# A change to a kernel

A Trainium2 kernel in raw Bass for eight cores. Each change is traced through the code before it is run; then its result is given, and at the end why.

## The inputs

From the reference program:

~~~python
kernel_name = 'mk_conv_seq_d2_conv_nchw256_258f44'
~~~

The reference program's inputs, by name, type and shape, before any split over the cores:

~~~text
x: float32 [4, 256, 64, 64]
L0_conv_theta_w: float32 [128, 256]
L0_conv_theta_b: float32 [128]
L0_conv_phi_w: float32 [128, 256]
L0_conv_phi_b: float32 [128]
L0_conv_g_w: float32 [128, 256]
L0_conv_g_b: float32 [128]
L0_conv_w_w: float32 [256, 128]
L0_conv_w_b: float32 [256]
L0_conv_gamma: float32 [256]
L0_conv_beta: float32 [256]
L1_conv_theta_w: float32 [32, 256]
L1_conv_theta_b: float32 [32]
L1_conv_phi_w: float32 [32, 256]
L1_conv_phi_b: float32 [32]
L1_conv_g_w: float32 [128, 256]
L1_conv_g_b: float32 [128]
L1_conv_out_w: float32 [256, 128]
L1_conv_out_b: float32 [256]
L1_conv_gamma: float32 [1]
~~~

## The kernel

This version passes the check below. Parts that the changes do not touch are left out, as marked.

~~~python
from contextlib import ExitStack
import concourse.bass as bass
from concourse import mybir
F32 = mybir.dt.float32
F32R = mybir.dt.float32r
ALU = mybir.AluOpType
ACT = mybir.ActivationFunctionType
AX = mybir.AxisListType
CORES = 8
P = 128
B, C, HW = 4, 256, 4096
W_IMG = 64
KT = C // P
CH = 512
NC = HW // CH
NP = B * NC
TL = CH // P
J = HW // 4
JC = J // P
NT = NC * B // CORES
D = C // 8
DV = C // 2
W1 = 2 * D + DV
PCH = CH // 4
NS = NT * TL
NE = NT * TL
AHEAD = 7
EARLY = 6
LAG = 2
PRING = 4
SLOTS = 2
BN_EPS = 1e-5
EXP_LN_SET = 6
XRING = 8
XTR = 6
X_LOADS = {20: 0, 22: 1, 24: 2, 26: 3, 27: 4, 28: 5, 30: 6, 31: 7}
X_SPLITS = {19: (0,), 21: (1,), 23: (2,), 27: (3,), 29: (4,), 30: (5,), 31: (6, 7)}
EARLY_CONSTS_FROM, LATE_CONSTS_FROM = 2, 16
FIRST_STAGE, STAGE_STEP = 1, 1
LEAD = 2
OWN_Y_EARLY = {30: 0, 31: 1}
LATE_SPLITS = 24
GPRING = 4
PROJECTED = "ttttttttgggggggg"
PROJECTIONS = [("tp" if kind == "t" else "g", PROJECTED[:i].count(kind)) for i, kind in enumerate(PROJECTED)]
WEIGHT_X_STEP = PROJECTIONS[PROJECTIONS.index(("tp", NC - 1)) + 1]
BANKS_P = 4
def shift_step(m):
    return TL * m + TL + 1 - AHEAD
def shift_of(s):
    return next((m for m in range(1, NT) if shift_step(m) == s), None)
W_GH, W_GL = 0, KT * DV
W_TA = W_GL + KT * DV
W_SET = W_TA + KT * P
XW = 2 * C + 2
SYMW = C + 2
GRAM_A, GRAM_B, GRAM_C = 0, 1, 2
S_VAR, S_RT, S_S, S_H, S_CW, S_D, S_FB, S_GB, S_BT, S_BG, S_RG, S_V, S_EPS, S_W = \
    0, 2, 4, 6, 8, 12, 14, 16, 18, 19, 20, 22, 24, 26
V_WB, V_GAM, V_BETA, V_BO, V_BTP, V_BG, V_G, V_BP, V_W = 0, 2, 4, 6, 8, 9, 10, 11, 12
SYM, TEE, KAY, ZEE, COV, STAGES = 0, 1, 2, 3, 4, 5
DVE_RESULTS = STAGES - 1
SIGNS = (1.0, 1.0, 1.0, -1.0, 1.0, -1.0 / B)
NX = len(SIGNS)
U_W = 2 * B + 1
COV_W = U_W + DV
ALL_W = COV_W + U_W + 2
def nonlocal_then_attention(nc, xT_in, x, wpT, wgtT, wtb, wwT, ww, w1T, woT, bgB, cols, eye, out):
    with ExitStack() as ctx:
        def sb(name, shape, dt=F32):
            return ctx.enter_context(nc.sbuf_tensor(name, shape, dt))
        def sem(name):
            return ctx.enter_context(nc.semaphore(name))
        with nc.sbuf_tensor("xl", [P, NC, 2, KT, CH], F32) as xl_t:
            pass
        with (nc.sbuf_tensor("expT", [P, PRING, 2, CH], F32) as expT,
              nc.sbuf_tensor("pT", [P, PRING, 2, 2, CH], F32R) as pT):
# ... lines 78 to 81 left out
        ident = sb("ident", [P, P])
# ... lines 83 to 90 left out
        hl = sb("hl", [P, 2, KT, SYMW])
        e_s, t1_s = sb("e", [P, KT, C]), sb("t1", [P, KT, DV])
        gb_s, k_s = sb("gb", [P, DV]), sb("k", [P, DV])
        st_s, z_s = sb("st", [P, DV + NX]), sb("z", [P, DV + NX + 1])
# ... lines 95 to 106 left out
        with (nc.sbuf_tensor("in_ring", [P, XRING, TL, C], F32) as xt_in,
              nc.sbuf_tensor("xT", [P, XTR, TL, XW], F32R) as xT_t):
# ... lines 109 to 114 left out
        oh, ol = sb("oh", [P, CH], F32R), sb("ol", [P, CH], F32R)
        ostage = sb("ostage", [P, KT, CH])
        y_t = sb("y", [P, NT, 2, CH], F32R)
        xadd = sb("xadd", [P, 2, KT, CH])
        nmax, den = sb("nmax", [P, 2, TL]), sb("den", [P, 2, TL])
        lnden, shift = sb("lnden", [P, TL]), sb("shift", [P, TL])
        shift_r, shift2 = sb("shift_r", [P, TL], F32R), sb("shift2", [P, TL, 2])
        psum = ctx.enter_context(nc.psum_tensor("psum", [P, 8, 512], F32))
        B_TP, B_STEP, B_O, B_Y = 4, 4, 6, 7
        def slot(e):
            o = 2 * (e % SLOTS)
            return psum[:, o:o + 2]
        def shift_bank(m):
            return psum[:, B_STEP] if m == 0 else psum[:, B_STEP + 1]
        xin = [sem(f"xin{i}") for i in range(XRING)]
        xin_first = [sem(f"xin_first{h}") for h in range(2)]
        consts, consts_late = sem("consts"), sem("consts_late")
        tr_hi, tr_lo = sem("tr_hi"), sem("tr_lo")
        ones_set, signs_set, biases_set = sem("ones_set"), sem("signs_set"), sem("biases_set")
        gram_mm, gram_hl, gram_ev = sem("gram_mm"), sem("gram_hl"), sem("gram_ev")
        mid_mm = sem("mid_mm")
        mid_ev = sem("mid_ev")
        bias_row_mm, bias_row_out, theta_mm, theta_out = sem("bias_row_mm"), sem("bias_row_out"), sem("theta_mm"), sem("theta_out")
        s_theta_mm, s_theta_out, z_out, z_cols = sem("s_theta_mm"), sem("s_theta_out"), sem("z_out"), sem("z_cols")
        own_mm, own_ev = sem("own_mm"), sem("own_ev")
        chain = sem("chain")
        var_mm = sem("var_mm")
        variance, root = sem("variance"), sem("root")
        d_ready, bias_mm, bias_ev = sem("d_ready"), sem("bias_mm"), sem("bias_ev")
        sw_ready, sww_ready = sem("sw_ready"), sem("sww_ready")
        w1_hi, w1_lo = sem("w1_hi"), sem("w1_lo")
# ... lines 146 to 155 left out
        th4 = [sem(f"th4_{i}") for i in range(NT)]
        phi_pool, phi_hi, phi_two, phi_lo = sem("phi_pool"), sem("phi_hi"), sem("phi_two"), sem("phi_lo")
        one_rows = sem("one_rows")
        g_mm, g_raw, g_bias = sem("g_mm"), sem("g_raw"), sem("g_bias")
        gt_mm, gt_hi, gt_lo = sem("gt_mm"), sem("gt_hi"), sem("gt_lo")
        e1_mm, mx, ex1, ln_done = sem("e1_mm"), sem("mx"), sem("ex1"), sem("ln_done")
        sh_all, sh_hi, sh_two = sem("sh_all"), sem("sh_hi"), sem("sh_two")
        sh_mm, sh_row = sem("sh_mm"), sem("sh_row")
        e2_mm, ex2, pt_hi, pt_lo = sem("e2_mm"), sem("ex2"), sem("pt_hi"), sem("pt_lo")
        pv_mm, o_hi, o_lo = sem("pv_mm"), sem("o_hi"), sem("o_lo")
        y_mm, y_ev, stored = sem("y_mm"), sem("y_ev"), [sem(f"stored{m}") for m in range(KT)]
        x_v = x.rearrange("(k p) n -> p k n", p=P)
        xT_v = xT_in.rearrange("b (c p t) k -> b c p t k", c=NC, p=P)
        out_v = out.rearrange("(k p) n -> p k n", p=P)
        def chunk_in(n):
            return 16 * (n // XRING + (n % XRING > 0))
        def half(h):
            return slice(h * TL // 2, (h + 1) * TL // 2)
        def xT_hi(n):
            return xT_t[:, n % XTR, :, 0:C]
        def xT_lo(n):
            return xT_t[:, n % XTR, :, C + 2:XW]
        def gram_bank(b, which):
            return psum[:, 2 + 3 * (b % 2) + which]
        def xs(p):
            return xs_t[:, p]
        def xl(p):
            return xl_t[:, p, 1]
        def smc(off, n=1, parts=P):
            return sm[0:parts, off:off + n]
        def wk(off, n):
            return wset[:, off:off + KT * n].rearrange("p (k n) -> p k n", k=KT)
        def bank(kind, p):
            return B_TP + PROJECTIONS.index((kind, p)) % BANKS_P
        def tp_bank(p):
            return bank("tp", p)
        def g_at(i):
            return PROJECTIONS[i][1] if 0 <= i < len(PROJECTIONS) and PROJECTIONS[i][0] == "g" else None
        def blocks_at(i):
            return [e for e in range(EARLY) if i == len(PROJECTIONS) - EARLY + e]
        def g_bank(p):
            return bank("g", p)
        def y_bank(t, m):
            return m if t == NT - 1 else B_Y
        def pooled(ap):
            return ap.rearrange("p (r i c j) -> p r c i j", i=2, j=2, c=W_IMG // 2)
        def pool_grid(ap):
            return ap.rearrange("p (r c) -> p r c", c=W_IMG // 2)
        early_consts = ((vc[:], cols), (wpT_s[:], wpT), (wtb_s[:], wtb), (ident[:], eye), (wgtT_s[:], wgtT), (bgB_s[:], bgB))
        late_consts = ((wwT_s[:], wwT), (ww_s[:, :, 0:DV], ww), (w1T_s[:], w1T), (wo_s[:], woT))
        def stages_at(n):
            return [(b, stage) for b in range(B) for stage in range(STAGES) if NC * (b + 1) + FIRST_STAGE + STAGE_STEP * stage == n]
        def own_bank(t):
            return psum[:, (4, 2, 3, 5)[t]]
        covu_flat = covu[:].rearrange("p s c -> p (s c)")
        def u_at(b):
            return covu[:, :, 2 * b:2 * b + 3]
        block = ctx.enter_context(nc.Block())
        @block.sync
        def _(sp):
            for n in range(NP):
                b, c = divmod(n, NC)
                if n >= XRING:
                    sp.wait_ge(tr_lo, n - XRING + 2)
                if n == 0:
                    for h in range(2):
                        sp.dma_start(xt_in[:, 0, half(h)], xT_v[0, 0][:, half(h)]).then_inc(xin_first[h], 16)
                else:
                    sp.dma_start(xt_in[:, n % XRING], xT_v[b, c]).then_inc(xin[n % XRING], 16)
                if 0 <= n - EARLY_CONSTS_FROM < len(early_consts):
                    sp.dma_start(*early_consts[n - EARLY_CONSTS_FROM]).then_inc(consts, 16)
                if 0 <= n - LATE_CONSTS_FROM < len(late_consts):
                    sp.dma_start(*late_consts[n - LATE_CONSTS_FROM]).then_inc(consts_late, 16)
                if n in X_LOADS:
                    p = X_LOADS[n]
                    sp.dma_start(xl(p), x_v[:, :, p * CH:(p + 1) * CH]).then_inc(xst[p], 16)
            for m in range(NT):
                sp.wait_ge(th_hi, m + 1)
                sp.dma_start(theta4[2 * D:3 * D, m].bitcast(F32), theta4[0:D, m].bitcast(F32)).then_inc(th4[m], 16)
            def load_xadd(t):
                sp.dma_start(xadd[:, t % 2], x_v[:, :, t * CH:(t + 1) * CH]).then_inc(xadd_in[t % 2], 16)
            load_xadd(0)
            load_xadd(1)
            for t in range(NT):
                for m in range(KT):
                    sp.wait_ge(y_ev, KT * t + m + 1)
                    sp.dma_start(out_v[:, m, t * CH:(t + 1) * CH], ostage[:, m]).then_inc(stored[m], 16)
                if t + 2 < NT:
                    load_xadd(t + 2)
            for m in range(KT):
                sp.wait_ge(stored[m], 16 * NT)
        @block.gpsimd
        def _(pool):
            nc.gpsimd.memset(xT_t[:, :, :, C:C + 2].bitcast(F32), 1.0).then_inc(ones_set, 1)
            nc.gpsimd.memset(smc(S_EPS), BN_EPS)
            for i, sign in enumerate(SIGNS):
                nc.gpsimd.memset(signs[:, i:i + 1], sign)
                ins = nc.gpsimd.memset(theta_bias[:, i:i + 1], sign if i % 3 else 0.0)
            nc.gpsimd.memset(offs[:], 0.0).then_inc(signs_set, 1)
            pool.wait_ge(signs_set, 1)
            pool.wait_ge(consts, 16 * len(early_consts))
            nc.gpsimd.tensor_copy(z_s[:, DV + NX:DV + NX + 1], wtb_s[:, C:C + 1])
            nc.gpsimd.tensor_scalar(theta_bias[:], theta_bias[:], wtb_s[:, C:C + 1], None, ALU.mult).then_inc(biases_set, 1)
            pool.wait_ge(biases_set, 1)
            for b in range(B):
                pool.wait_ge(s_theta_out, b + 1)
                nc.gpsimd.tensor_tensor(z_s[:, DV:DV + NX], st_s[:, DV:DV + NX], theta_bias[:], ALU.add).then_inc(z_cols, 1)
            pool.wait_ge(gram_mm, NP)
            pool.wait_ge(tr_lo, NP + 1)
            pool.wait_ge(z_cols, B)
            nc.gpsimd.memset(phi4[3 * D:3 * D + 2].bitcast(F32), 1.0).then_inc(one_rows, 1)
            pool.wait_ge(one_rows, 1)
            def keys_out(p):
                part = slice(p * PCH, (p + 1) * PCH)
                pool.wait_ge(phi_hi, p + 1)
                nc.gpsimd.tensor_scalar(phi4[0:D, part], phib[D:2 * D, p % 2], 1.0, 1.0, ALU.mult, ALU.mult).then_inc(phi_two, 1)
                pool.wait_ge(phi_two, p + 1)
                nc.gpsimd.tensor_tensor(phi4[2 * D:3 * D, part], phib[D:2 * D, p % 2], phi4[D:2 * D, part], ALU.subtract).then_inc(phi_lo, 1)
                pool.wait_ge(phi_lo, p + 1)
            for p in range(NC):
                keys_out(p)
            def probs_hi(s):
                pool.wait_ge(ex2, 2 * (s + 1))
                if s >= PRING:
                    pool.wait_ge(pv_mm, s - PRING + 1)
                nc.gpsimd.tensor_scalar(pT[:, s % PRING, 0], expT[:, s % PRING], 1.0, 1.0, ALU.mult, ALU.mult).then_inc(pt_hi, 1)
            for s in range(NS):
                probs_hi(s)
        @block.scalar
        def _(act):
            def gram_out(b):
                act.wait_ge(gram_mm, NC * (b + 1))
                if b >= 2:
                    act.wait_ge(mid_ev, DVE_RESULTS * (b - 2) + 1)
                for m in range(KT):
                    ins = nc.scalar.activation(hl[:, b % 2, m], gram_bank(b, (GRAM_A, GRAM_B)[m])[:, 0:SYMW], ACT.Copy, scale=1.0 / HW)
                ins.then_inc(gram_hl, 1)
            def image_out(b, stage):
                if stage == SYM:
                    act.wait_ge(bias_row_mm, b + 1)
                    nc.scalar.copy(gb_s[:], psum[:, 1, C:C + P]).then_inc(bias_row_out, 1)
                elif stage == TEE:
                    act.wait_ge(theta_mm, b + 1)
                    nc.scalar.copy(r_s[:, :, 0:DV], psum[:, 0, 0:C].rearrange("p (k n) -> p k n", k=KT)).then_inc(theta_out, 1)
                elif stage == KAY:
                    act.wait_ge(s_theta_mm, b + 1)
                    if b >= 1:
                        act.wait_ge(z_cols, b)
                    nc.scalar.copy(st_s[:], psum[:, 0, C:C + P + NX]).then_inc(s_theta_out, 1)
                elif stage == ZEE:
                    act.wait_ge(mid_mm, STAGES * b + ZEE + 1)
                    nc.scalar.copy(z_s[:, 0:DV], psum[:, 1, 0:DV]).then_inc(z_out, 1)
            def own_v_out():
                act.wait_ge(own_mm, 1)
                nc.scalar.copy(vt_hi[:], psum[:, 1, 0:C].rearrange("p (k n) -> p k n", k=KT)).then_inc(vt_high, 1)
                nc.scalar.copy(v_s[:], psum[:, 1, C:2 * C]).then_inc(own_ev, 1)
            def own_a_out():
                act.wait_ge(own_mm, 2)
                nc.scalar.copy(a_s[:], psum[:, 1].rearrange("p (k n) -> p k n", k=KT)).then_inc(own_ev, 1)
            def own_y_hi(t):
                act.wait_ge(vx_mm, t + 1)
                nc.scalar.copy(y_t[:, t, 0], own_bank(t)).then_inc(vx_hi, 1)
            def split_hi(p):
                act.wait_ge(xst[p], 16)
                nc.scalar.copy(xs(p)[:, 0], xl(p)).then_inc(xs_hi, 1)
            for n in range(NP):
                if n == 0:
                    for h in range(2):
                        act.wait_ge(xin_first[h], 16)
                        nc.scalar.copy(xT_hi(0)[:, half(h)], xt_in[:, 0, half(h)]).then_inc(tr_hi, 1)
                    continue
                act.wait_ge(xin[n % XRING], chunk_in(n))
                if n >= XTR:
                    act.wait_ge(gram_mm, n - XTR + 1)
                nc.scalar.copy(xT_hi(n), xt_in[:, n % XRING]).then_inc(tr_hi, 1)
                if n % NC == FIRST_STAGE and n > NC:
                    gram_out(n // NC - 1)
                for b, stage in stages_at(n - LEAD):
                    image_out(b, stage)
                    if (b, stage) == (0, COV):
                        own_v_out()
                    if (b, stage) == (1, COV):
                        own_a_out()
                if n == LATE_SPLITS:
                    act.wait_ge(consts_late, 16 * len(late_consts))
                    nc.scalar.copy(w1_parts[:, :, 0:2 * D], w1T_s[:, :, DV:W1]).then_inc(w1_hi, 1)
                for p in X_SPLITS.get(n, ()):
                    split_hi(p)
# ... lines 344 to 355 left out
            act.wait_ge(wy_mm, 1)
            nc.scalar.copy(wy_parts[:, 0:2 * D], psum[:, 1, 448:448 + 2 * D]).then_inc(wy_hi, 1)
            def weight_tp_hi():
                act.wait_ge(w_sum, 1)
                nc.scalar.copy(wk(W_TA, P)[:, :, 0:2 * D], w32[:, :, DV:W1]).then_inc(w_hi, 1)
            def weight_g_hi():
                act.wait_ge(w_sum, 2)
                nc.scalar.copy(wk(W_GH, DV), w32[:, :, 0:DV]).then_inc(w_hi, 1)
            def scaled_w():
                for m in range(KT):
                    ins = nc.scalar.activation(sww_s[:, m], ww_s[:, m, 0:DV], ACT.Copy, scale=smc(S_S + m))
                ins.then_inc(sww_ready, 1)
            def theta_hi(p):
                act.wait_ge(th_mm, p + 1)
                if p == 0:
                    act.wait_ge(bias_ev, 1)
                nc.scalar.activation(theta4[0:D, p], psum[0:D, tp_bank(p)], ACT.Identity, bias=smc(S_BT, 1, D)).then_inc(th_hi, 1)
            def phi_hi_out(p):
                act.wait_ge(phi_pool, p + 1)
                if p >= 2:
                    act.wait_ge(phi_lo, p - 1)
                for place in (phib[D:2 * D, p % 2], phi4[D:2 * D, p * PCH:(p + 1) * PCH]):
                    ins = nc.scalar.activation(place, phip[D:2 * D, p % 2], ACT.Identity, bias=sm[D:2 * D, S_BT:S_BT + 1])
                ins.then_inc(phi_hi, 1)
            def bias_g(p):
                act.wait_ge(g_raw, p + 1)
                if p == 0:
                    act.wait_ge(bias_ev, 2)
                if p >= GPRING:
                    act.wait_ge(gt_mm, p - GPRING + 1)
                nc.scalar.activation(gpool[:, p % GPRING], graw[:, p % 2], ACT.Identity, bias=smc(S_BG)).then_inc(g_bias, 1)
            def turned_g_hi(p):
                act.wait_ge(gt_mm, p + 1)
                nc.scalar.copy(gT[:, 0, p], psum[:, g_bank(p), 0:P]).then_inc(gt_hi, 1)
            def exponent1(e):
                m, r = divmod(e, TL)
                act.wait_ge(mx, e + 1)
                if r == 0 and m >= 2:
                    act.wait_ge(ln_done, m - 1)
                nc.scalar.activation(slot(e), slot(e), ACT.Exp, bias=nmax[:, m % 2, r:r + 1],
                                     accum_out=den[:, m % 2, r:r + 1]).then_inc(ex1, 1)
                if r == TL - 1:
                    act.wait_ge(ex1, e + 1)
                    if m >= 1:
                        act.wait_ge(sh_all, m)
                    nc.scalar.activation(lnden[:], den[:, m % 2], ACT.Ln).then_inc(ln_done, 1)
            def shift_row(m):
                act.wait_ge(sh_mm, m + 1)
                nc.scalar.copy(theta4[3 * D:3 * D + 2, m], shift_bank(m)[0:2]).then_inc(sh_row, 1)
            def exponent2(s):
                if s >= PRING:
                    act.wait_ge(pt_lo, s - PRING + 1)
                for jj in range(2):
                    act.wait_ge(e2_mm, 2 * s + jj + 1)
                    nc.scalar.activation(expT[:, s % PRING, jj], psum[:, B_STEP + jj], ACT.Exp).then_inc(ex2, 1)
            def attn_hi(t):
                act.wait_ge(pv_mm, TL * (t + 1))
                if t >= 1:
                    act.wait_ge(y_mm, KT * t)
                nc.scalar.copy(oh[:], psum[:, B_O]).then_inc(o_hi, 1)
            def weight_x_hi():
                act.wait_ge(wx_mm, 1)
                nc.scalar.copy(wxh[:], psum[:, 2, 0:C]).then_inc(wx_hi, 1)
            for i, (kind, p) in enumerate(PROJECTIONS):
                if kind == "tp" and p < NT:
                    theta_hi(p)
                if i >= 1 and PROJECTIONS[i - 1][0] == "tp":
                    phi_hi_out(PROJECTIONS[i - 1][1])
                if kind == "tp":
# ... lines 425 to 428 left out
                    if p == NT:
                        scaled_w()
                else:
                    bias_g(p)
                if (kind, p) == WEIGHT_X_STEP:
# ... lines 434 to 443 left out
            for s in range(NS + LAG + 1):
                t, q = divmod(s - LAG, TL)
                if q == 0 and 1 <= t <= NT:
                    attn_hi(t - 1)
                if s < NS:
                    exponent2(s)
                if s + AHEAD - 1 < NE:
                    exponent1(s + AHEAD - 1)
                if shift_of(s) is not None:
                    shift_row(shift_of(s))
        @block.tensor
        def _(pe):
            def split_product(o, wh, wl, vh, vl, start, stop):
                nc.tensor.matmul(o, wh, vh, start=start, stop=False)
                nc.tensor.matmul(o, wl, vh, start=False, stop=False)
                return nc.tensor.matmul(o, wh, vl, start=False, stop=stop)
            def gram(n):
                b, c = divmod(n, NC)
                if n > 0:
                    pe.wait_ge(tr_lo, n + 2)
                else:
                    pe.wait_ge(ones_set, 1)
                if c == 0 and b >= 2:
                    pe.wait_ge(gram_ev, b - 1)
                for t in range(TL):
                    if n == 0 and t % (TL // 2) == 0:
                        pe.wait_ge(tr_lo, t // (TL // 2) + 1)
                    first, last = c == 0 and t == 0, c == NC - 1 and t == TL - 1
                    own = xT_t[:, n % XTR, t]
                    low = own[:, C + 2:XW]
                    nc.tensor.matmul(gram_bank(b, GRAM_C)[:, 0:SYMW], own[:, 0:P], own[:, 0:SYMW], start=first, stop=last)
                    nc.tensor.matmul(gram_bank(b, GRAM_A)[:, 0:SYMW], low[:, 0:P], own[:, 0:SYMW], start=first, stop=False)
                    nc.tensor.matmul(gram_bank(b, GRAM_B)[:, 0:SYMW], low[:, P:2 * P], own[:, 0:SYMW], start=first, stop=last)
                    ins = nc.tensor.matmul(gram_bank(b, GRAM_A)[:, SYMW:SYMW + P + 2], own[:, P:2 * P], own[:, P:SYMW], start=False, stop=last)
                ins.then_inc(gram_mm, 1)
            def image_product(b, stage):
                if stage == SYM:
                    pe.wait_ge(gram_hl, b + 1)
                    if b >= 1:
                        pe.wait_ge(mid_ev, DVE_RESULTS * b)
                    for m, k in ((0, 0), (0, 1), (1, 1)):
                        nc.tensor.transpose(psum[:, 0, m * C + k * P:m * C + (k + 1) * P], hl[:, b % 2, k, m * P:(m + 1) * P], ident[:])
                    pe.wait_ge(gram_ev, b + 1)
                    nc.tensor.transpose(psum[:, 0, C:C + P], s1[:, b % 2, 0, P:2 * P], ident[:]).then_inc(mid_mm, 1)
                    if b == 1:
                        pe.wait_ge(vt_parts, 1)
                    if 1 <= b <= 2:
                        pe.wait_ge(own_ev, b)
                    for k in range(KT):
                        nc.tensor.matmul(psum[:, 1, C:C + P], s1[:, b % 2, k, C:C + 1].to_broadcast([P, P]), wgtT_s[:, k, 0:DV],
                                         start=(k == 0), stop=False)
                    nc.tensor.matmul(psum[:, 1, C:C + P], ident[:], bgB_s[:], start=False, stop=True).then_inc(bias_row_mm, 1)
                elif stage == TEE:
                    pe.wait_ge(bias_row_out, b + 1)
                    pe.wait_ge(mid_ev, DVE_RESULTS * b + 1)
                    for m in range(KT):
                        for k in range(KT):
                            ins = nc.tensor.matmul(psum[:, 1, m * P:(m + 1) * P], e_s[:, k, m * P:(m + 1) * P], wgtT_s[:, k, 0:DV],
                                                   start=(k == 0), stop=(k == KT - 1))
                    ins.then_inc(mid_mm, 1)
                    for m in range(KT):
                        for k in range(KT):
                            ins = nc.tensor.matmul(psum[:, 0, m * P:(m + 1) * P], e_s[:, k, m * P:(m + 1) * P], wgtT_s[:, k, DV:C],
                                                   start=(k == 0), stop=(k == KT - 1))
                    ins.then_inc(theta_mm, 1)
                elif stage == KAY:
                    pe.wait_ge(mid_ev, DVE_RESULTS * b + 2)
                    for k in range(KT):
                        ins = nc.tensor.matmul(psum[:, 1, 3 * P:4 * P], wpT_s[:, k], t1_s[:, k], start=(k == 0), stop=(k == KT - 1))
                    ins.then_inc(mid_mm, 1)
                    pe.wait_ge(theta_out, b + 1)
                    for k in range(KT):
                        ins = nc.tensor.matmul(psum[:, 0, C:C + P + NX], wgtT_s[:, k, DV:C], r_s[:, k], start=(k == 0), stop=(k == KT - 1))
                    ins.then_inc(s_theta_mm, 1)
                elif stage == ZEE:
                    pe.wait_ge(s_theta_out, b + 1)
                    pe.wait_ge(mid_ev, DVE_RESULTS * b + 3)
                    nc.tensor.matmul(psum[:, 1, 0:P], st_s[:, 0:DV], k_s[:], start=True, stop=True).then_inc(mid_mm, 1)
                else:
                    pe.wait_ge(z_cols, b + 1)
                    pe.wait_ge(z_out, b + 1)
                    if b == 0:
                        pe.wait_ge(biases_set, 1)
                    nc.tensor.matmul(psum[:, 0, 0:P + NX + 1], k_s[:], z_s[:], start=True, stop=True).then_inc(mid_mm, 1)
            def own_v():
                for m in range(KT):
                    nc.tensor.matmul(psum[:, 1, m * P:(m + 1) * P], wtb_s[:, m * P:(m + 1) * P], k_s[:], start=True, stop=True)
                nc.tensor.matmul(psum[:, 1, C:2 * C], k_s[:], wtb_s[:, 0:C], start=True, stop=True).then_inc(own_mm, 1)
            def own_a():
                pe.wait_ge(consts_late, 16 * len(late_consts))
                for m in range(KT):
                    ins = nc.tensor.matmul(psum[:, 1, m * C:(m + 1) * C], wwT_s[:, m * P:(m + 1) * P], v_s[:], start=True, stop=True)
                ins.then_inc(own_mm, 1)
            def own_y(t):
                pe.wait_ge(xs_lo, t + 1)
                pe.wait_ge(vt_parts, 1)
                for k in range(KT):
                    ins = split_product(own_bank(t), vt_hi[:, k], vt_lo[:, k], xs(t)[:, 0, k], xs(t)[:, 1, k], k == 0, k == KT - 1)
                ins.then_inc(vx_mm, 1)
            for n in range(NP):
                gram(n)
                for b, stage in stages_at(n):
                    image_product(b, stage)
                    if (b, stage) == (0, COV):
                        own_v()
                    if (b, stage) == (1, COV):
                        own_a()
                if n in OWN_Y_EARLY:
                    own_y(OWN_Y_EARLY[n])
            def project_first(p, k):
                if p == 0 and k == 0:
                    pe.wait_ge(w1_lo, 1)
                if p <= 1 and k == 0:
                    pe.wait_ge(vx_lo, 1 if p == 0 else NT)
                w = w1_parts[:, k]
                split_product(psum[0:2 * D, tp_bank(p)], w[:, 0:2 * D], w[:, 2 * D:4 * D], xs(p)[:, 0, k], xs(p)[:, 1, k], k == 0, False)
# ... lines 560 to 571 left out
            for m in range(KT):
                ins = nc.tensor.matmul(psum[:, 0, m * C:m * C + ALL_W], wwT_s[:, m * P:(m + 1) * P], covu_flat[:, 0:ALL_W],
                                       start=True, stop=True)
            ins.then_inc(var_mm, 1)
            for part in first_parts:
                project_first(*part)
            def weight_product(at, cols):
                for m in range(KT):
                    for k in range(KT):
                        ins = nc.tensor.matmul(psum[:, at, m * W1 + cols.start:m * W1 + cols.stop], a_s[:, k, m * P:(m + 1) * P],
                                               sw1_s[:, k, cols], start=(k == 0), stop=(k == KT - 1))
                ins.then_inc(w_mm, 1)
# ... lines 584 to 594 left out
            def bias_g_product():
                for k in range(KT):
                    ins = nc.tensor.matmul(psum[:, 1, P:P + 1], w1T_s[:, k, 0:DV], smc(S_D + k), start=(k == 0), stop=(k == KT - 1))
                ins.then_inc(bias_mm, 1)
            def project_second(p):
                if p == 0:
                    pe.wait_ge(wy_lo, 1)
                split_product(psum[0:2 * D, tp_bank(p)], wy_parts[:, 0:2 * D], wy_parts[:, 2 * D:4 * D], y_t[:, p, 0], y_t[:, p, 1],
                              False, True).then_inc(th_mm, 1)
            def project_theta(p):
                pe.wait_ge(xs_lo, p + 1)
                if p == NT:
                    pe.wait_ge(w_lo, 1)
                x_p = xs(p)
                for k in range(KT):
                    w = wk(W_TA, P)[:, k]
                    ins = split_product(psum[0:2 * D, tp_bank(p)], w[:, 0:2 * D], w[:, 2 * D:4 * D], x_p[:, 0, k], x_p[:, 1, k],
                                        k == 0, k == KT - 1)
                ins.then_inc(th_mm, 1)
            def project_g(p):
                if p == 0:
                    pe.wait_ge(w_lo, 2)
                pe.wait_ge(xs_lo, p + 1)
                x_p = xs(p)
                for k in range(KT):
                    ins = split_product(psum[:, g_bank(p)], wk(W_GH, DV)[:, k], wk(W_GL, DV)[:, k], x_p[:, 0, k], x_p[:, 1, k],
                                        k == 0, k == KT - 1)
                ins.then_inc(g_mm, 1)
            def turn_g(p):
                pe.wait_ge(g_bias, p + 1)
                nc.tensor.transpose(psum[:, g_bank(p), 0:P], gpool[:, p % GPRING], ident[:]).then_inc(gt_mm, 1)
            def weight_x_product():
                pe.wait_ge(sww_ready, 1)
                for k in range(KT):
                    ins = nc.tensor.transpose(psum[:, 2, k * P:(k + 1) * P], sww_s[:, k], ident[:])
                ins.then_inc(wx_mm, 1)
            def energies1(e):
                m, r = divmod(e, TL)
                if r == 0:
                    pe.wait_ge(th4[m], 16)
# ... lines 635 to 645 left out
            def turn_shift(m):
                pe.wait_ge(sh_two, m + 1)
                if m == 0:
                    pe.wait_ge(gt_lo, PROJECTIONS[-BANKS_P][1] + 1)
                else:
                    pe.wait_ge(ex2, 2 * (shift_step(m) + 1))
                for r in range(TL):
                    ins = nc.tensor.transpose(shift_bank(m)[0:2, r * P:(r + 1) * P], shift2[:, r], ident[:])
                ins.then_inc(sh_mm, 1)
            def energies2(s):
# ... lines 656 to 661 left out
                for jj in range(2):
# ... lines 663 to 666 left out
                    nc.tensor.matmul(psum[:, B_STEP + jj], phi4[0:3 * D + 2, (2 * q + jj) * P:(2 * q + jj + 1) * P],
                                     theta4[0:3 * D + 2, t], start=True, stop=True).then_inc(e2_mm, 1)
            def attend(s):
                t, q = divmod(s, TL)
# ... lines 671 to 681 left out
            def x1_part(t, m):
                if t == 0 and m == 0:
                    pe.wait_ge(wx_lo, 1)
                    pe.wait_ge(gt_lo, NC)
                if t == NT - 1:
                    pe.wait_ge(ex1, NE)
                    pe.wait_ge(sh_row, NT)
                elif KT * t + m >= 1:
                    pe.wait_ge(y_ev, KT * t + m)
                part = slice(m * P, (m + 1) * P)
                split_product(psum[:, y_bank(t, m)], wxh[:, part], wxl[:, part], y_t[:, t, 0], y_t[:, t, 1], True, False)
            def convolve(t, m):
                pe.wait_ge(o_lo, t + 1)
                if t == 0 and m == 0:
                    pe.wait_ge(wo_done, 1)
                split_product(psum[:, y_bank(t, m)], woh[:, m * P:(m + 1) * P], wol[:, m * P:(m + 1) * P], oh[:], ol[:],
                              False, True).then_inc(y_mm, 1)
            for i, (kind, p) in enumerate(PROJECTIONS):
                if i >= BANKS_P:
# ... lines 701 to 726 left out
            for s in range(NS + LAG + 2):
                t, q = divmod(s - LAG, TL)
                if s < NS:
                    energies2(s)
                if s + AHEAD < NE:
                    energies1(s + AHEAD)
                if s == 0:
                    x1_part(0, 0)
                if q == 0 and 2 <= t < NT:
                    x1_part(t - 1, 0)
                if s == NS - 2:
# ... lines 738 to 741 left out
                if shift_of(s) is not None:
                    turn_shift(shift_of(s))
                if q == 0 and 1 <= t <= NT:
                    convolve(t - 1, 0)
                if q == 1 and 1 <= t <= NT:
                    if t < NT:
                        x1_part(t - 1, 1)
                    convolve(t - 1, 1)
        @block.vector
        def _(dve):
            tt, ts, stt, cp = nc.vector.tensor_tensor, nc.vector.tensor_scalar, nc.vector.scalar_tensor_tensor, nc.vector.tensor_copy
            steps = [0]
            def then(ins):
                steps[0] += 1
                ins.then_inc(chain, 1)
                dve.wait_ge(chain, steps[0])
            def gram_sum(b):
                dve.wait_ge(gram_hl, b + 1)
                s, low = s1[:, b % 2], hl[:, b % 2]
                stt(s[:, 0], gram_bank(b, GRAM_C)[:, 0:SYMW], 1.0 / HW, low[:, 0], ALU.mult, ALU.add)
                stt(s[:, 1, P:SYMW], gram_bank(b, GRAM_A)[:, SYMW:SYMW + P + 2], 1.0 / HW, low[:, 1, P:SYMW], ALU.mult, ALU.add)
                cp(s[:, 1, 0:P], low[:, 1, 0:P]).then_inc(gram_ev, 1)
                if b == 0:
                    dve.wait_ge(signs_set, 1)
                dve.wait_ge(gram_ev, b + 1)
                for k in range(KT):
                    ts(r_s[:, k, DV:DV + NX], signs[:], s[:, k, C:C + 1], None, ALU.mult)
            def image_result(b, stage):
# ... lines 770 to 773 left out
                if stage == SYM:
                    ins = tt(e_s[:], psum[:, 0].rearrange("p (k n) -> p k n", k=KT), s1[:, b % 2, :, 0:C], ALU.add)
                elif stage == TEE:
                    for m in range(KT):
                        ins = stt(t1_s[:, m], bgB_s[:], mean[:, m], psum[:, 1, m * P:(m + 1) * P], ALU.mult, ALU.add)
                elif stage == KAY:
                    dve.wait_ge(bias_row_out, b + 1)
                    ins = stt(k_s[:], gb_s[:], vc[:, V_BP:V_BP + 1], psum[:, 1, 3 * P:4 * P], ALU.mult, ALU.add)
                else:
                    columns = psum[:, 0, P:P + NX].rearrange("p (s c) -> p s c", s=2)
                    if b == 0:
                        cp(covu[:, 1, U_W:U_W + 2], psum[:, 0, P + 1:P + NX + 1:NX - 1])
                        then(tt(u_at(0), columns, offs[:], ALU.add))
                        ins = cp(covu[:, 0, U_W:COV_W], psum[:, 0, 0:P])
                    else:
                        tt(u_at(b), columns, offs[:], ALU.add).then_inc(chain, 1)
                        steps[0] += 1
                        ins = tt(covu[:, 0, U_W:COV_W], psum[:, 0, 0:P], covu[:, 0, U_W:COV_W], ALU.add)
                ins.then_inc(mid_ev, 1)
                if stage == COV and b == 0:
                    ts(minus_own[:], covu[:, :, 2], -1.0, None, ALU.mult)
                    then(ts(offs[:, :, 1:3], covu[:, :, 1:3], -1.0, None, ALU.mult))
                    then(nc.vector.memset(covu[:, :, 1], 0.0))
                elif stage == COV and b < B - 1:
                    dve.wait_ge(chain, steps[0])
                    then(tt(offs[:, :, 2], covu[:, :, 2 * b + 2], minus_own[:], ALU.add))
            def own_v_lo():
                dve.wait_ge(vt_high, 1)
                dve.wait_ge(own_ev, 1)
                tt(vt_lo[:], psum[:, 1, 0:C].rearrange("p (k n) -> p k n", k=KT), vt_hi[:], ALU.subtract).then_inc(vt_parts, 1)
            def split_x(p):
                dve.wait_ge(xs_hi, p + 1)
                tt(xs(p)[:, 1], xl(p), xs(p)[:, 0], ALU.subtract).then_inc(xs_lo, 1)
            for n in range(NP):
                b, c = divmod(n, NC)
                if n == 0:
                    for h in range(2):
                        dve.wait_ge(tr_hi, h + 1)
                        tt(xT_lo(0)[:, half(h)], xt_in[:, 0, half(h)], xT_hi(0)[:, half(h)], ALU.subtract).then_inc(tr_lo, 1)
                    continue
                dve.wait_ge(tr_hi, n + 2)
                tt(xT_lo(n), xt_in[:, n % XRING], xT_hi(n), ALU.subtract).then_inc(tr_lo, 1)
                if b >= 1 and c == FIRST_STAGE:
                    gram_sum(b - 1)
                for done, stage in stages_at(n - LEAD):
                    image_result(done, stage)
                    if (done, stage) == (0, COV):
                        own_v_lo()
                if n == LATE_SPLITS:
                    dve.wait_ge(consts_late, 16 * len(late_consts))
                    then(ts(gwo[:], wo_s[:], vc[:, V_G:V_G + 1], None, ALU.mult))
                    then(cp(woh[:], gwo[:]))
                    tt(wol[:], gwo[:], woh[:], ALU.subtract).then_inc(wo_done, 1)
                    dve.wait_ge(w1_hi, 1)
                    tt(w1_parts[:, :, 2 * D:4 * D], w1T_s[:, :, DV:W1], w1_parts[:, :, 0:2 * D], ALU.subtract).then_inc(w1_lo, 1)
                for p in X_SPLITS.get(n, ()):
                    split_x(p)
            def own_y_lo(t):
                dve.wait_ge(vx_hi, t + 1)
                tt(y_t[:, t, 1], own_bank(t), y_t[:, t, 0], ALU.subtract).then_inc(vx_lo, 1)
            own_y_lo(0)
            gram_sum(B - 1)
# ... lines 836 to 855 left out
            then(ins)
            then(tt(smc(S_D, KT), cw[:, :, 1], cw[:, :, 0], ALU.subtract))
            then(stt(smc(S_D, KT), products[:, :, U_W - 1], -1.0 / B, smc(S_D, KT), ALU.mult, ALU.add))
            dve.wait_ge(root, 1)
            then(nc.vector.reciprocal(r, smc(S_RT, KT)))
            tt(smc(S_RG, KT), r, vc[:, V_GAM:V_GAM + KT], ALU.mult)
            then(stt(h, r, -0.5, r, ALU.mult, ALU.mult))
            then(tt(h, h, v, ALU.mult))
            then(stt(r, h, 1.5, smc(S_RG, KT), ALU.add, ALU.mult))
            for cols in (slice(DV, W1), slice(0, DV)):
# ... lines 866 to 868 left out
            dve.wait_ge(wy_hi, 1)
            tt(wy_parts[:, 2 * D:4 * D], psum[:, 1, 448:448 + 2 * D], wy_parts[:, 0:2 * D], ALU.subtract).then_inc(wy_lo, 1)
            then(tt(smc(S_D, KT), smc(S_D, KT), smc(S_S, KT), ALU.mult))
            tt(smc(S_D, KT), smc(S_D, KT), vc[:, V_BETA:V_BETA + KT], ALU.add).then_inc(d_ready, 1)
            dve.wait_ge(bias_mm, 1)
            ts(smc(S_BT, 1, 2 * D), psum[0:2 * D, 0, 500:501], vc[0:2 * D, V_BTP:V_BTP + 1], None, ALU.add).then_inc(bias_ev, 1)
            def weight_sum(i, cols):
                dve.wait_ge(w_mm, i + 1)
                o = psum[:, 2 + i, 0:KT * W1].rearrange("p (k n) -> p k n", k=KT)
                tt(w32[:, :, cols], o[:, :, cols], w1T_s[:, :, cols], ALU.add).then_inc(w_sum, 1)
            def weight_tp_lo():
                dve.wait_ge(w_hi, 1)
                tt(wk(W_TA, P)[:, :, 2 * D:4 * D], w32[:, :, DV:W1], wk(W_TA, P)[:, :, 0:2 * D], ALU.subtract).then_inc(w_lo, 1)
            def weight_g_lo():
                dve.wait_ge(w_hi, 2)
                tt(wk(W_GL, DV), w32[:, :, 0:DV], wk(W_GH, DV), ALU.subtract).then_inc(w_lo, 1)
                dve.wait_ge(bias_mm, 2)
                ts(smc(S_BG), psum[:, 1, P:P + 1], vc[:, V_BG:V_BG + 1], None, ALU.add).then_inc(bias_ev, 1)
            def output_bias():
                then(ts(smc(S_GB, KT), vc[:, V_BO:V_BO + KT], vc[:, V_G:V_G + 1], None, ALU.mult))
                tt(smc(S_FB, KT), smc(S_D, KT), smc(S_GB, KT), ALU.add)
            def weight_x_lo():
                dve.wait_ge(wx_hi, 1)
                tt(wxl[:], psum[:, 2, 0:C], wxh[:], ALU.subtract).then_inc(wx_lo, 1)
            def y_out(t, m):
                dve.wait_ge(y_mm, KT * t + m + 1)
                dve.wait_ge(xadd_in[t % 2], 16 * (t // 2 + 1))
                if t >= 1:
                    dve.wait_ge(stored[m], 16 * t)
                stt(ostage[:, m], psum[:, y_bank(t, m)], smc(S_FB + m), xadd[:, t % 2, m], ALU.add, ALU.add).then_inc(y_ev, 1)
            def theta_lo(p):
                dve.wait_ge(th_hi, p + 1)
                stt(theta4[D:2 * D, p], psum[0:D, tp_bank(p)], smc(S_BT, 1, D), theta4[0:D, p], ALU.add, ALU.subtract).then_inc(th_lo, 1)
            def pool_phi(p):
                dve.wait_ge(th_mm, p + 1)
                if p >= 2:
                    dve.wait_ge(phi_hi, p - 1)
                nc.vector.tensor_reduce(pool_grid(phip[D:2 * D, p % 2]), pooled(psum[D:2 * D, tp_bank(p)]), AX.XY, ALU.max).then_inc(phi_pool, 1)
            def pool_g(p):
                dve.wait_ge(g_mm, p + 1)
                if p >= 2:
                    dve.wait_ge(g_bias, p - 1)
                nc.vector.tensor_reduce(pool_grid(graw[:, p % 2]), pooled(psum[:, g_bank(p)]), AX.XY, ALU.max).then_inc(g_raw, 1)
            def split_g(p):
                dve.wait_ge(gt_hi, p + 1)
                tt(gT[:, 1, p], psum[:, g_bank(p), 0:P], gT[:, 0, p], ALU.subtract).then_inc(gt_lo, 1)
            def row_max(e):
                m, r = divmod(e, TL)
                dve.wait_ge(e1_mm, e + 1)
                if m >= 2 and r == 0:
                    dve.wait_ge(ex1, TL * (m - 1))
                    dve.wait_ge(sh_all, m - 1)
                nc.vector.tensor_reduce(nmax[:, m % 2, r:r + 1], slot(e), AX.XY, ALU.max, negate=True).then_inc(mx, 1)
            def make_shift(m):
                dve.wait_ge(ln_done, m + 1)
                tt(shift[:], nmax[:, m % 2], lnden[:], ALU.subtract).then_inc(sh_all, 1)
                dve.wait_ge(sh_all, m + 1)
                cp(shift_r[:], shift[:]).then_inc(sh_hi, 1)
                dve.wait_ge(sh_hi, m + 1)
                if m >= 1:
                    dve.wait_ge(sh_mm, m)
                cp(shift2[:, :, 0], shift_r[:])
                tt(shift2[:, :, 1], shift[:], shift_r[:], ALU.subtract).then_inc(sh_two, 1)
            def probs_lo(s):
                dve.wait_ge(pt_hi, s + 1)
                tt(pT[:, s % PRING, 1], expT[:, s % PRING], pT[:, s % PRING, 0], ALU.subtract).then_inc(pt_lo, 1)
            def attn_lo(t):
                dve.wait_ge(o_hi, t + 1)
                tt(ol[:], psum[:, B_O], oh[:], ALU.subtract).then_inc(o_lo, 1)
            for i, (kind, p) in enumerate(PROJECTIONS):
                if g_at(i - 3) is not None:
# ... lines 940 to 979 left out
def kernel(**inputs):
# ... lines 981 to 983 left out
    def a(name):
        return np.asarray(inputs[name])
    def tiles(w):
        return np.ascontiguousarray(w.reshape(KT, P, -1).transpose(1, 0, 2))
    def col(v):
        return tiles(v.reshape(-1, 1)).reshape(P, KT) if v.size == C else v.reshape(-1, 1)
    xin = a("x").reshape(B, C, HW)
# ... lines 991 to 1012 left out
    for core in range(CORES):
        image, half = divmod(core, halves)
# ... lines 1015 to 1021 left out
    args = [nc.dram_tensor("in_" + n, v.shape, mybir.dt.from_np(v.dtype), kind="ExternalInput").ap() for n, v in maps[0].items()]
    out = nc.dram_tensor("out_y", (C, HW // halves), F32, kind="ExternalOutput").ap()
# ... lines 1024 to 1028 left out
~~~

## The check

Each version is built for the chip and then run in the instruction-level simulator with its race detector on. The run must end, and the outputs must be finite and agree with the reference within bounds. A version can fail by a data race, a semaphore race, a deadlock, NaN or inf, wrong values, a read of memory that it has not written, or a refusal by the build. The simulator fills memory that was never written with NaN and refuses most reads of bytes that still belong to an earlier tile. The race detector takes semaphore waits and drains, with what follows from them, as order. Queue order serves between TensorE's matmuls and transposes, except in the row-tile case below; on another engine it does not order a compute instruction's write after an earlier compute instruction's read, whatever the distance. It also counts as data races, when nothing orders them, two engines on one PSUM bank and 32-partition quadrant, reads included; two matmuls from different row tiles of one tiling mode into one bank and quadrant; and two Pool instructions in which different Q7 cores both read or both write the same 16 partitions, the cores being counted from each operand's start partition. A wait on an engine's compute instruction covers its earlier compute instructions. Most reads of SBUF or PSUM bytes last written under another tensor's name are refused, padding included.

## Change 1, to the kernel above

~~~diff
--- before.py
+++ after.py
@@ -35,7 +35,10 @@
 XTR = 6
 X_LOADS = {20: 0, 22: 1, 24: 2, 26: 3, 27: 4, 28: 5, 30: 6, 31: 7}
 X_SPLITS = {19: (0,), 21: (1,), 23: (2,), 27: (3,), 29: (4,), 30: (5,), 31: (6, 7)}
-EARLY_CONSTS_FROM, LATE_CONSTS_FROM = 2, 16
+EARLY_CONSTS_FROM, LATE_CONSTS_FROM = 6, 16
+HALVED = 2
+PACED = 6
+WARM = 2
 FIRST_STAGE, STAGE_STEP = 1, 1
 LEAD = 2
 OWN_Y_EARLY = {30: 0, 31: 1}
@@ -127,7 +130,8 @@
         def shift_bank(m):
             return psum[:, B_STEP] if m == 0 else psum[:, B_STEP + 1]
         xin = [sem(f"xin{i}") for i in range(XRING)]
-        xin_first = [sem(f"xin_first{h}") for h in range(2)]
+        xin_first = [[sem(f"xin_first{n}_{h}") for h in range(2)] for n in range(HALVED)]
+        warm_set = sem("warm_set")
         consts, consts_late = sem("consts"), sem("consts_late")
         tr_hi, tr_lo = sem("tr_hi"), sem("tr_lo")
         ones_set, signs_set, biases_set = sem("ones_set"), sem("signs_set"), sem("biases_set")
@@ -168,7 +172,15 @@
         xT_v = xT_in.rearrange("b (c p t) k -> b c p t k", c=NC, p=P)
         out_v = out.rearrange("(k p) n -> p k n", p=P)
         def chunk_in(n):
-            return 16 * (n // XRING + (n % XRING > 0))
+            return 16 * (n // XRING + (n % XRING >= HALVED))
+        def wait_chunk(engine, n):
+            if n < HALVED:
+                for h in range(2):
+                    engine.wait_ge(xin_first[n][h], 16)
+            else:
+                engine.wait_ge(xin[n % XRING], chunk_in(n))
+        def split_through(n):
+            return n + 1 + min(n + 1, HALVED)
         def half(h):
             return slice(h * TL // 2, (h + 1) * TL // 2)
         def xT_hi(n):
@@ -216,10 +228,12 @@
             for n in range(NP):
                 b, c = divmod(n, NC)
                 if n >= XRING:
-                    sp.wait_ge(tr_lo, n - XRING + 2)
-                if n == 0:
+                    sp.wait_ge(tr_lo, split_through(n - XRING))
+                elif 2 <= n < PACED:
+                    wait_chunk(sp, n - 2)
+                if n < HALVED:
                     for h in range(2):
-                        sp.dma_start(xt_in[:, 0, half(h)], xT_v[0, 0][:, half(h)]).then_inc(xin_first[h], 16)
+                        sp.dma_start(xt_in[:, n, half(h)], xT_v[0, n][:, half(h)]).then_inc(xin_first[n][h], 16)
                 else:
                     sp.dma_start(xt_in[:, n % XRING], xT_v[b, c]).then_inc(xin[n % XRING], 16)
                 if 0 <= n - EARLY_CONSTS_FROM < len(early_consts):
@@ -247,6 +261,7 @@
         @block.gpsimd
         def _(pool):
             nc.gpsimd.memset(xT_t[:, :, :, C:C + 2].bitcast(F32), 1.0).then_inc(ones_set, 1)
+            nc.gpsimd.memset(e_s[:], 1.0).then_inc(warm_set, 1)
             nc.gpsimd.memset(smc(S_EPS), BN_EPS)
             for i, sign in enumerate(SIGNS):
                 nc.gpsimd.memset(signs[:, i:i + 1], sign)
@@ -261,7 +276,7 @@
                 pool.wait_ge(s_theta_out, b + 1)
                 nc.gpsimd.tensor_tensor(z_s[:, DV:DV + NX], st_s[:, DV:DV + NX], theta_bias[:], ALU.add).then_inc(z_cols, 1)
             pool.wait_ge(gram_mm, NP)
-            pool.wait_ge(tr_lo, NP + 1)
+            pool.wait_ge(tr_lo, split_through(NP - 1))
             pool.wait_ge(z_cols, B)
             nc.gpsimd.memset(phi4[3 * D:3 * D + 2].bitcast(F32), 1.0).then_inc(one_rows, 1)
             pool.wait_ge(one_rows, 1)
@@ -319,10 +334,10 @@
                 act.wait_ge(xst[p], 16)
                 nc.scalar.copy(xs(p)[:, 0], xl(p)).then_inc(xs_hi, 1)
             for n in range(NP):
-                if n == 0:
+                if n < HALVED:
                     for h in range(2):
-                        act.wait_ge(xin_first[h], 16)
-                        nc.scalar.copy(xT_hi(0)[:, half(h)], xt_in[:, 0, half(h)]).then_inc(tr_hi, 1)
+                        act.wait_ge(xin_first[n][h], 16)
+                        nc.scalar.copy(xT_hi(n)[:, half(h)], xt_in[:, n, half(h)]).then_inc(tr_hi, 1)
                     continue
                 act.wait_ge(xin[n % XRING], chunk_in(n))
                 if n >= XTR:
@@ -459,15 +474,15 @@
                 return nc.tensor.matmul(o, wh, vl, start=False, stop=stop)
             def gram(n):
                 b, c = divmod(n, NC)
-                if n > 0:
-                    pe.wait_ge(tr_lo, n + 2)
-                else:
+                if n >= HALVED:
+                    pe.wait_ge(tr_lo, split_through(n))
+                elif n == 0:
                     pe.wait_ge(ones_set, 1)
                 if c == 0 and b >= 2:
                     pe.wait_ge(gram_ev, b - 1)
                 for t in range(TL):
-                    if n == 0 and t % (TL // 2) == 0:
-                        pe.wait_ge(tr_lo, t // (TL // 2) + 1)
+                    if n < HALVED and t % (TL // 2) == 0:
+                        pe.wait_ge(tr_lo, 2 * n + t // (TL // 2) + 1)
                     first, last = c == 0 and t == 0, c == NC - 1 and t == TL - 1
                     own = xT_t[:, n % XTR, t]
                     low = own[:, C + 2:XW]
@@ -479,6 +494,8 @@
             def image_product(b, stage):
                 if stage == SYM:
                     pe.wait_ge(gram_hl, b + 1)
+                    if b == 0:
+                        pe.wait_ge(consts, 16 * len(early_consts))
                     if b >= 1:
                         pe.wait_ge(mid_ev, DVE_RESULTS * b)
                     for m, k in ((0, 0), (0, 1), (1, 1)):
@@ -540,6 +557,9 @@
                 for k in range(KT):
                     ins = split_product(own_bank(t), vt_hi[:, k], vt_lo[:, k], xs(t)[:, 0, k], xs(t)[:, 1, k], k == 0, k == KT - 1)
                 ins.then_inc(vx_mm, 1)
+            pe.wait_ge(warm_set, 1)
+            for _ in range(WARM):
+                nc.tensor.matmul(psum[:, 0], e_s[:, 0, 0:P], e_s[:].rearrange("p k n -> p (k n)"), start=True, stop=True)
             for n in range(NP):
                 gram(n)
                 for b, stage in stages_at(n):
@@ -806,12 +826,12 @@
                 tt(xs(p)[:, 1], xl(p), xs(p)[:, 0], ALU.subtract).then_inc(xs_lo, 1)
             for n in range(NP):
                 b, c = divmod(n, NC)
-                if n == 0:
+                if n < HALVED:
                     for h in range(2):
-                        dve.wait_ge(tr_hi, h + 1)
-                        tt(xT_lo(0)[:, half(h)], xt_in[:, 0, half(h)], xT_hi(0)[:, half(h)], ALU.subtract).then_inc(tr_lo, 1)
+                        dve.wait_ge(tr_hi, 2 * n + h + 1)
+                        tt(xT_lo(n)[:, half(h)], xt_in[:, n, half(h)], xT_hi(n)[:, half(h)], ALU.subtract).then_inc(tr_lo, 1)
                     continue
-                dve.wait_ge(tr_hi, n + 2)
+                dve.wait_ge(tr_hi, split_through(n))
                 tt(xT_lo(n), xt_in[:, n % XRING], xT_hi(n), ALU.subtract).then_inc(tr_lo, 1)
                 if b >= 1 and c == FIRST_STAGE:
                     gram_sum(b - 1)
~~~

### Trace

1. Hunks, in order.
- Constants: early constants move to trips 6 to 11; HALVED=2, PACED=6 and WARM=2 are new.
- Semaphores: `xin_first` grows from two to four; `warm_set` is new.
- Helpers: `chunk_in` changes; `wait_chunk` and `split_through` are new.
- SP: paced waits on trips 2 to 5, a new reuse wait, chunk 1 loaded in halves.
- Pool: a memset of `e_s`, and a new `tr_lo` count before `phi4`.
- ACT: chunk 1 copied in halves.
- PE: `gram` waits by halves for n<2; SYM of image 0 waits on `consts`; two matmuls on `e_s` into bank 0.
- DVE: chunk 1 subtracted in halves, with the `tr_hi` counts to match.

2. Load counts. Chunks 0 and 1 now increment only `xin_first[n][h]`, so `xin[0]` and `xin[1]` receive their first increment at n=8 and n=9. `chunk_in(8)` = 16*(1+(0>=2)) = 16 and `chunk_in(9)` = 16. `chunk_in(2)` = 16 and `chunk_in(10)` = 32. `chunk_in(24)` = 48, where the loads 8, 16 and 24 give 48. The last one, `chunk_in(31)` = 16*(3+1) = 64, matches loads 7, 15, 23 and 31. All agree, and each equals the full total of increments issued by then.

Could two loads in flight share one semaphore and meet a wait with mixed increments? Load n+8 is issued only after `sp.wait_ge(tr_lo, split_through(n))`, and that subtraction follows ACT's wait on load n. No overlap is possible.

3. Split counts. `tr_hi` and `tr_lo` rise by 2 for n=0, by 2 for n=1, then by 1 each. After n they hold 2, 4, 5, 6, ..., and 34 after n=31. `split_through(0)`=2, `(1)`=4, `(2)`=5, `(31)`=32+2=34. Exact.
- DVE's halves wait for `2*n+h+1`: 1, 2, 3, 4, the order in which ACT increments.
- PE's `gram(1)` waits for 2+0+1=3 at t=0 and 4 at t=2; `half(0)` covers t=0,1 and `half(1)` covers t=2,3. `gram(0)` waits for 1 and 2.
- Pool waits for 34 before `phi4`, which is every subtraction.

Each wait covers exactly the half it reads.

4. Are bytes of the rings reused too early? `xt_in` slot 0 is reloaded at n=8 after `tr_lo`>=2, so both subtractions of chunk 0 are over, and ACT's copies came before them through `tr_hi`. Slot 1 at n=9 needs 4, so both halves of chunk 1 are done. For `xT`, ACT at n=6 waits `gram_mm` 1, at n=7 waits 2; `gram_mm` still rises once per chunk. DVE's write of the low part follows ACT's `tr_hi`, hence the same wait. Nothing is weakened.

5. Skipped work from `continue` at n=1: on ACT, `gram_out` needs n>8, `stages_at(-1)` is empty since stages start at n=9, and `X_SPLITS` starts at 19. On DVE, `b >= 1` is false. Nothing is lost.

6. Pacing on SP: n=2 waits both halves of chunk 0, n=3 both halves of chunk 1, n=4 `xin[2]`>=16, n=5 `xin[3]`>=16. All those loads were issued earlier on SP, so the waits end. Reuse waits begin at n=8; the `elif` covers only 2..5.

7. Constants arriving later. Issue happens at n=6..11, one per trip; the late ones stay at 16..19. Who reads the early ones before they land? PE's first use is `ident[:]` in SYM of image 0, at n=9, and the new line `pe.wait_ge(consts, 16 * len(early_consts))` stands before that transpose with 96, the full total. `wgtT_s`, `bgB_s`, `wpT_s` and PE's `wtb_s` reads follow on that queue. Pool waits on `consts` itself before `wtb_s`. DVE reads `bgB_s` at TEE and `vc` at KAY. The head of `image_result` is left out, but KAY's printed `dve.wait_ge(bias_row_out, b + 1)` already leads back through ACT and `bias_row_mm` to PE's wait. At TEE the DVE reads PE's bank 1 result, whose wait lies in the unseen head; that head is unchanged.

Does this new wait close a cycle? PE stops after `gram(9)`. The sixth constant needs SP to pass n=11, which needs `tr_lo`>=`split_through(3)`=6, that is chunk 3's subtraction. ACT's copies of chunks 0 to 5 wait on no PE work, and DVE follows ACT. So SP reaches n=11 and the wait ends. Pool, held on the same count, has already released `ones_set`, `warm_set` and `signs_set`; `biases_set` is wanted only at COV.

8. The warm matmuls. `e_s` is [128,2,256] fp32. Stationary `e_s[:, 0, 0:P]` is 128 by 128, moving `e_s[:].rearrange(...)` is 128 by 512, output `psum[:, 0]` is 512 fp32, one 2 KiB bank. This fits the Trainium skill's TensorE page, which allows 512 moving columns for all dtypes. Bytes are written under the name `e_s` by Pool before `pe.wait_ge(warm_set, 1)`, so no unwritten read. Pool's memset is fp32 in SBUF. Its two neighbours write `xT_t` and `sm`, different bytes from `e_s`.

Who writes `e_s` next? DVE at SYM, `ins = tt(e_s[:], psum[:, 0]..., s1...)`. It reads bank 0 after PE's transposes, and any wait for those covers the earlier warm matmuls, which themselves followed `warm_set`. Separately, DVE has already met `gram_hl`>=1 in `gram_sum(0)`, issued earlier in its queue at n=9: ACT raised that after `gram_mm`>=8, and those grams come after the warm matmuls on PE. So the write-after-read and the write-after-write are both ordered by printed waits.

9. Bank 0 afterwards. Do the warm sums of 128 leak into results? SYM writes columns 0-127, 128-255, 384-511 from the three transposes and 256-383 from the fourth, all 512. Could set `has_written` bits make those transposes add? The Trainium skill's PSUM page excludes that only for 1- and 2-byte transposes; for fp32 it notes that the output bits are set. But image 1 reuses the same columns after image 0 left bits set there, and its transposes must overwrite too; their helper therefore has to start a fresh group, whose first matmul clears the bits. The fourth transpose clears bits only, not data. No ACT or DVE instruction touches bank 0 until SYM results, and gram uses banks 2 to 7. Both matmuls occupy the full array, so queue order serves.

10. Left-out lines may mention these semaphores, but a count there that the old total of 33 met is still reachable with 34. Three more semaphores are added; no new SBUF tensor.

11. Weighing. No fault is found. The riskiest new access is Pool's memset of `e_s` against DVE's later write, closed by `dve.wait_ge(gram_hl, b + 1)` after the grams that follow the warm matmuls. The later constants are closed by the new `consts` wait in SYM. The forecast is that the check passes.

Verdict before the run: it passes the check (chance of passing: 90 in 100).

### Result

The version passed the check. It also gave the right result on a Trainium2 chip.

## Why change 1 passed

A near version failed with a data race:

~~~text
RaceCondition: Single-core race (core 0)
READ(ident) without proper synchronization with prior op WRITE(ident) that updates consts to 64, but this READ only waited on consts >= 48. The prior op is SDMA packets on HWDGE queue of SP (qSPDynamicHW) engines 0,1,2,3,4,5,6,7,8,9,10,11,12,13,14,15 (#15 on engine 0).
Prior Instruction I-75 :  SP DMACopy out=[dt.float32@ident_set:[[128, 128], [1, 128]]] in=[dt.float32@in_eye_set:[[128, 128], [1, 128]]] queue=qSPDynamicHW mode=Copy oob_is_err=True cce_op=AluOpType.bypass single_packet=False ant_dge_precooked=True  update:S[consts]+=16
[cut]
~~~

From that version to this one:

~~~diff
--- before.py
+++ after.py
@@ -495,4 +495,6 @@
                 if stage == SYM:
                     pe.wait_ge(gram_hl, b + 1)
+                    if b == 0:
+                        pe.wait_ge(consts, 16 * len(early_consts))
                     if b >= 1:
                         pe.wait_ge(mid_ev, DVE_RESULTS * b)
~~~

The place that could most easily have broken is PE's first read of `ident`, in the SYM stage of image 0, after `gram(9)`. In the earlier kernel no printed PE line waits on `consts`. Queue position protected the read: with `EARLY_CONSTS_FROM` 2, the six constants were issued on trips 2 to 7, before the load of chunk 9. PE needs chunk 9's split. By the DMA skill page, a semaphore increment lands only after every earlier write of that SDMA engine, so a later load on all 16 engines covers the constants.

With 6, the constants go out on trips 6 to 11, each after its trip's chunk load. Before chunk 9's load stand only `vc`, `wpT_s` and `wtb_s`, which is 3 * 16 = 48. `ident` is the fourth, issued after that load, and brings `consts` to 64. The near version's message gives exactly these numbers: a WRITE "that updates consts to 64" and a READ that "only waited on consts >= 48". No printed line waits for 48 on `consts`, so that figure is likely the order inherited through chunk 9.

`pe.wait_ge(consts, 16 * len(early_consts))` waits for 96, the full total. It covers `ident`, `wgtT_s` and `bgB_s`, and PE's later reads follow it.

The trace in hindsight. Step 7 decided it: it found `ident[:]` in SYM of image 0 as PE's first use, the new wait for 96 before it, and no cycle, since trip 11 needs only `tr_lo` at 6. It did not say that chunk 9's load alone would cover 48 and miss `ident`, which fits the 48 and 64 in the message. Step 9's reset by the transpose helper was a guess, and step 10 and part of steps 7 and 8 (the head of `image_result`) rested on left-out lines. The simulator pass settles these for the simulator; the reported right chip result supports the bank 0 values there.

To carry over. When a DMA is moved later on a queue, check whether a reader had no wait of its own and relied on a later load's semaphore to cover it. Count which transfers still precede that load, and look for an explicit wait on the full count before the first read.
